# A change to a kernel

A Trainium2 kernel in raw Bass. Each change is traced through the code before it is run; then its result is given, and at the end why.

## The inputs

From the reference program:

~~~python
kernel_name = 'mk_adj_ffn_d1_adj_r2_10da6a'
_drawn_inputs = setup_inputs
def setup_inputs(seed: int=0):
    np.random.seed(seed)
    _w = jnp.asarray
    def _rec_inputs():
        import jax
        import jax.numpy as jnp
        _gk = jax.random.key(seed)
        x = -0.0002928 + 1 * jax.random.normal(jax.random.fold_in(_gk, 1), (128, 64, 128), jnp.float32)
        _a = jax.random.bernoulli(jax.random.fold_in(_gk, 2), 0.125, (64, 64))
        _a = jnp.logical_or(_a, jnp.swapaxes(_a, -1, -2))
        _a = jnp.logical_or(_a, jnp.eye(64, dtype=bool))
        adj = _a.astype(jnp.int32)
        return (x, adj)
    x, adj = _rec_inputs()
    def _L0_gnn_setup():
        import jax, jax.numpy as jnp
        import numpy as np
        ALPHA = 0.2
        key = jax.random.key(seed)
        k1, k2, k3, k4 = jax.random.split(key, 4)
        B, N, Din, Dout = (8, 1024, 128, 128)
        h = jax.random.normal(k1, (B, N, Din), dtype=jnp.float32)
        adj = jax.random.randint(k2, (N, N), 0, 2, dtype=jnp.int32)
        w_bound = float(np.sqrt(6.0 / (Din + Dout)))
        a_bound = float(np.sqrt(6.0 / (2 * Dout + 1)))
        W = jax.random.uniform(k3, (Din, Dout), dtype=jnp.float32, minval=-w_bound, maxval=w_bound)
        a = jax.random.uniform(k4, (2 * Dout, 1), dtype=jnp.float32, minval=-a_bound, maxval=a_bound)
        return {'h': h, 'adj': adj, 'W': W, 'a': a}
    _L0_gnn_all = _L0_gnn_setup()
    _L0_gnn_in = {k: v for k, v in _L0_gnn_all.items() if k in ('W', 'a')}
    del _L0_gnn_all
    def _L0_ffn_setup():
        import jax, jax.numpy as jnp
        import numpy as np
        B, S, D, H, E, K = (8, 4096, 128, 512, 8, 2)
        key = jax.random.key(seed)
        ks = jax.random.split(key, 7)
        s_in = 1.0 / np.sqrt(D)
        s_hid = 1.0 / np.sqrt(H)
        return {'x': jax.random.normal(ks[0], (B, S, D), dtype=jnp.float32), 'Wg': jax.random.uniform(ks[1], (E, D), jnp.float32, -s_in, s_in), 'bg': jax.random.uniform(ks[2], (E,), jnp.float32, -s_in, s_in), 'W1': jax.random.uniform(ks[3], (E, H, D), jnp.float32, -s_in, s_in), 'b1': jax.random.uniform(ks[4], (E, H), jnp.float32, -s_in, s_in), 'W2': jax.random.uniform(ks[5], (E, D, H), jnp.float32, -s_hid, s_hid), 'b2': jax.random.uniform(ks[6], (E, D), jnp.float32, -s_hid, s_hid)}
    _L0_ffn_all = _L0_ffn_setup()
    _L0_ffn_in = {k: v for k, v in _L0_ffn_all.items() if k in ('Wg', 'bg', 'W1', 'b1', 'W2', 'b2')}
    del _L0_ffn_all
    return {'x': x, 'adj': adj, 'L0_gnn_W': _L0_gnn_in['W'], 'L0_gnn_a': _L0_gnn_in['a'], 'L0_ffn_Wg': _L0_ffn_in['Wg'], 'L0_ffn_bg': _L0_ffn_in['bg'], 'L0_ffn_W1': _L0_ffn_in['W1'], 'L0_ffn_b1': _L0_ffn_in['b1'], 'L0_ffn_W2': _L0_ffn_in['W2'], 'L0_ffn_b2': _L0_ffn_in['b2']}
def setup_inputs(seed=0):
    import zlib
    import numpy as np
    out = dict(_drawn_inputs(seed))
    spreads = {}
    factors = {'L0_ffn_b1': 4.006, 'L0_ffn_b2': 3.186}
    for name, (base, spread) in spreads.items():
        noise = np.random.default_rng([zlib.crc32(name.encode()), seed]).standard_normal(out[name].shape)
        drawn = base * np.exp(spread * noise) if base else spread * noise
        out[name] = jnp.asarray(drawn.astype(out[name].dtype))
    for name, factor in factors.items():
        out[name] = (out[name] * factor).astype(out[name].dtype)
    return out
~~~

## The kernel

This version passes the check below. Parts that the changes do not touch are left out, as marked.

~~~python
import concourse.bass as bass
from concourse import mybir
from contextlib import ExitStack
F32 = mybir.dt.float32
F32R = mybir.dt.float32r
BF16 = mybir.dt.bfloat16
I32 = mybir.dt.int32
U32 = mybir.dt.uint32
ALU = mybir.AluOpType
ACT = mybir.ActivationFunctionType
AX = mybir.AxisListType.X
P = 128
NODES = 64
TOKENS = 128 * NODES
D = 128
H = 512
E = 8
SUB = 4
GROUP = SUB * P
GROUPS = TOKENS // GROUP
HC = H // P
WEIGHT, ID = D, D + 1
ROW = D + 2
CAP = TOKENS + GROUP
EPS = 1e-5
SLOPE = 0.2
BATCHES = [slice(0, 1), slice(1, 4), slice(4, 8), slice(8, 12), slice(12, GROUPS)]
BATCH = 4
FULL = TOKENS // GROUP
BUFS = 4
QUADS = 7
STAGES = 5
MASKED = -1e30
META = 4
FIRST = 1
C_IDENT = 0
C_BEFORE = C_IDENT + P
C_EXPERT = C_BEFORE + P
C_BASE = C_EXPERT + 2 * SUB * E
C_TOKEN = C_BASE + SUB * E
C_PAD = C_TOKEN + 2 * SUB
C_FULL = C_PAD + SUB
C_END = C_FULL + FULL
def shape_constants(np):
    c = np.zeros((P, C_END), np.float32)
    c[:, C_IDENT:C_IDENT + P] = np.eye(P)
    c[:, C_BEFORE:C_BEFORE + P] = np.triu(np.ones((P, P)), 1)
    c[:, C_EXPERT:C_BASE] = np.tile(np.arange(E), 2 * SUB)
    c[:, C_BASE:C_TOKEN] = np.tile(np.arange(E) * CAP, SUB)
    for k in range(2):
        c[:, C_TOKEN + k * SUB:C_TOKEN + (k + 1) * SUB] = (np.arange(P)[:, None] * SUB + np.arange(SUB)[None, :]
                                                           + k * TOKENS - GROUP)
    c[:, C_PAD:C_FULL] = 2 * TOKENS + np.arange(P)[:, None] * SUB + np.arange(SUB)[None, :]
    c[:, C_FULL:C_END] = GROUP * (np.arange(FULL) + 1)
    return c
def gnn_moe_kernel(nc, x, adj, w, wt, a, wg_t, bg, w1_t, b1_t, w2_t, b2_t, consts, out):
    ctx = ExitStack()
    with ctx:
        def sb(name, shape, dt=F32):
            return ctx.enter_context(nc.sbuf_tensor(name, shape, dt))
        def sem(name):
            return ctx.enter_context(nc.semaphore(name))
        slots = nc.dram_tensor("expert_slots", [E * CAP, ROW], F32, kind="Internal").ap()
        moe_rows = nc.dram_tensor("moe_rows", [2 * TOKENS + GROUP, D], F32, kind="Internal").ap()
        moe_groups = moe_rows[0:2 * TOKENS, :].rearrange("(k g p s) d -> k g p (s d)", k=2, s=SUB, p=P)
        x_groups = x.rearrange("(g s p) d -> g p s d", s=SUB, p=P)
        out_groups = out.rearrange("(g s p) d -> g p s d", s=SUB, p=P)
# ... lines 68 to 87 left out
        w1_raw = sb("w1_raw", [P, E, H])
        w2_raw = sb("w2_raw", [P, E, HC, D])
        w1_hi = sb("w1_hi", [P, E, H], F32R)
        w1_lo = sb("w1_lo", [P, E, H], F32R)
        w2_hi = sb("w2_hi", [P, E, HC, D], F32R)
        w2_lo = sb("w2_lo", [P, E, HC, D], F32R)
        pad_rows = sb("pad_rows", [P, SUB, ROW])
        x_all = sb("x_all", [P, GROUPS, SUB, D])
# ... lines 96 to 120 left out
        rows = [sb(f"rows{q}", [P, 2, SUB, ROW]) for q in range(2)]
        xn2_t = sb("xn2_t", [P, GROUP])
        logit = sb("logit", [P, SUB, E])
        top = sb("top", [P, SUB, 8])
# ... lines 125 to 133 left out
        rank = sb("rank", [P, SUB, E])
        slot_p = sb("slot_p", [P, 2, SUB, E])
        slot_i = [sb(f"slot_i{q}", [P, 2 * SUB], I32) for q in range(2)]
        token_f = sb("token_f", [P, 2, SUB])
        count_f = sb("count_f", [P, GROUPS + 1, E])
        count_i = sb("count_i", [P, E], I32)
        blocks_f = sb("blocks_f", [P, E])
        blocks_i = sb("blocks_i", [P, E], I32)
        blocks_r = sb("blocks_r", [P, E])
        blocks_m = sb("blocks_m", [P, E])
        ones8 = sb("ones8", [P, E])
        until_f = sb("until_f", [P, E])
        until_i = sb("until_i", [P, E + 3], I32)
        low_f = sb("low_f", [P, 1])
        pairs_f = sb("pairs_f", [P, 1])
        short = sb("short", [P, FULL, 2, GROUPS // 2])
        due_f = sb("due_f", [P, FULL, 2])
        due_i = sb("due_i", [P, FULL, 2], I32)
        xs = sb("xs", [P, SUB, ROW])
        xh = sb("xh", [P, GROUP], F32R)
        xl = sb("xl", [P, GROUP], F32R)
        meta = sb("meta", [P, META, SUB, 2])
        hr = [v[:, :, :].rearrange("p s d -> p (s d)") for v in (z, score, prob, prob_t)]
        hh = sb("hh", [P, HC, GROUP], F32R)
        hl = sb("hl", [P, HC, GROUP], F32R)
        yb = sb("yb", [P, GROUP])
        ys = [hrelu, hexp, u, xr]
        ysi = [sb(f"ysi{b}", [P, SUB], I32) for b in range(BUFS)]
        def moe_in(k, g):
            first, second = ((w1_raw, w2_raw), (w1_hi, w2_hi))[k]
            if g < E:
                return first[:, g, :].bitcast(F32)
            return second[:, g - E, :, :].bitcast(F32).rearrange("p c d -> p (c d)")
        bank = [ctx.enter_context(nc.psum_tensor(f"bank{n}", [P, 512], F32)) for n in range(8)]
        ps_t1, ps_z, ps_wh, ps_tp, ps_av, ps_t3, ps_route, ps_setup = bank
        ps_gate, ps_rank, ps_count = ps_route[:, 0:SUB * E], ps_setup[:, 0:SUB * E], ps_setup[:, 64:64 + E]
        ps_h = bank[0:4]
        ps_x, ps_y, ps_yt = bank[4:7]
        c_w = sem("c_w")
        c_wt = sem("c_wt")
        c_a = sem("c_a")
        c_adj0 = sem("c_adj0")
        c_adj1 = sem("c_adj1")
        c_cst = sem("c_cst")
        c_wg = sem("c_wg")
# ... lines 179 to 238 left out
        rowid_ok = sem("rowid_ok")
        rowx_ok = sem("rowx_ok")
        rowp_ok = sem("rowp_ok")
        rank_ps = sem("rank_ps")
        rank_ok = sem("rank_ok")
        met = sem("met")
        slotp_ok = sem("slotp_ok")
        token_ok = sem("token_ok")
        slot_ok = sem("slot_ok")
        base_ok = sem("base_ok")
        count_ok = sem("count_ok")
        blocks_ok = sem("blocks_ok")
        table_ok = sem("table_ok")
        pads_out = sem("pads_out")
        pad0_out = sem("pad0_out")
        xs_in = sem("xs_in")
        xs_ps = sem("xs_ps")
        xh_ok = sem("xh_ok")
        xl_ok = sem("xl_ok")
        meta_ok = sem("meta_ok")
        h_ps = sem("h_ps")
        r_ok = sem("r_ok")
        hh_even_ok = sem("hh_even_ok")
        hh_odd_ok = sem("hh_odd_ok")
        hl_ok = sem("hl_ok")
# ... lines 264 to 267 left out
        stood = sem("stood")
        sum_ok = sem("sum_ok")
        final_ok = sem("final_ok")
        out_ok = sem("out_ok")
        due_met = sem("due_met")
        moe_got, moe_got1 = ([sem(f"{n}{g}") for g in range(GROUPS)] for n in ("moe_got", "moe_got1_"))
        x_in, rows_out = ([sem(f"{n}{q}") for q in range(2)] for n in ("x_in", "rows_out"))
        scattered = [sem(f"scattered{b}") for b in range(BUFS)]
        def tiles(ap):
            return ap[:, :].rearrange("p (t j) -> p t j", t=SUB)
        def later(n):
            return not isinstance(n, int) or n > 0
        def by_steps(eng, step):
            def at(t):
                step(t, [t - n if 0 <= t - n < GROUPS else None for n in range(STAGES)], t % 2, t // 2)
            for t in range(6):
                at(t)
            with eng.Fori(3, GROUPS // 2) as m:
                for q in range(2):
                    step(2 * m + q, [2 * m + (q - n) for n in range(STAGES)], q, m)
            for t in range(GROUPS, GROUPS + STAGES - 1):
                at(t)
        def block_bounds(eng):
            eng.wait_ge(table_ok, 1)
            return [0] + [eng.value_load(until_i[0:1, e:e + 1], min_val=1, max_val=TOKENS * 2 // GROUP + E)
                          for e in range(E)]
        def pairs_and_rest(eng):
            eng.wait_ge(table_ok, 1)
            return [eng.value_load(until_i[0:1, E + n:E + n + 1], min_val=1, max_val=most) for n, most in ((0, E), (1, 2))]
        def all_sent(eng, pairs, rest):
            for b in range(2):
                eng.wait_ge(scattered[b], pairs * (16 * SUB) + 16 * SUB * QUADS)
            eng.wait_ge(scattered[2], rest * (16 * SUB) + 16 * SUB * QUADS)
            eng.wait_ge(scattered[3], 16 * SUB * (QUADS + 1))
        block = ctx.enter_context(nc.Block())
        @block.sync
        def _(sp):
            sp.dma_start(a_sb[:, :], a).then_inc(c_a, 16)
            sp.dma_start(cst[:, :], consts).then_inc(c_cst, 16)
            sp.dma_start(x_all[:, 0, :, :], x_groups[0]).then_inc(x_in[0], 16)
            sp.dma_start(wt_sb[:, :], wt).then_inc(c_wt, 16)
            sp.wait_ge(int_zeros, 1)
            sp.dma_start(adj_i[0:NODES, 0:NODES], adj).then_inc(c_adj0, 16)
            sp.dma_start(adj_i[NODES:P, NODES:P], adj).then_inc(c_adj1, 16)
            sp.dma_start(w_sb[:, :], w).then_inc(c_w, 16)
            sp.dma_start(x_all[:, 1, :, :], x_groups[1]).then_inc(x_in[1], 16)
            sp.dma_start(wg_sb[:, :], wg_t).then_inc(c_wg, 16)
            sp.dma_start(bg_sb[:, :], bg.partition_broadcast(P)).then_inc(c_bg, 16)
            with sp.Fori(1, GROUPS // 2) as m:
                for q in range(2):
                    sp.wait_ge(x_in[q], 16 * m)
                    sp.dma_start(x_all[:, bass.ds(2 * m + q, 1), :, :],
                                 x_groups[bass.ds(2 * m + q, 1)].rearrange("g p s d -> p g s d")).then_inc(x_in[q], 16)
            sp.dma_start(w1_raw[:, :, :], w1_t).then_inc(c_w1, 16)
            sp.dma_start(w2_raw[:, :, :, :], w2_t).then_inc(c_w2, 16)
            sp.dma_start(b1_sb[:, :, :], b1_t).then_inc(c_b1, 16)
            sp.dma_start(b2_sb[:, :], b2_t).then_inc(c_b2, 16)
            def pass_on(m, q):
                g = 2 * m + q
                xn2_due, sent, passed = [v if isinstance(v, int) else nc.snap(v) for v in
                                         (SUB * g + SUB, 16 * 2 * SUB * m, 32 * g)]
                sp.wait_ge(xn2_ok, xn2_due)
                if later(m):
                    sp.wait_ge(rows_out[q], sent)
                if later(g):
                    sp.wait_ge(rowx_ok, passed)
                for k in range(2):
                    sp.dma_start(rows[q][:, k, :, 0:D], xn2[q][:, :, :]).then_inc(rowx_ok, 16)
# ... lines 336 to 341 left out
            sp.wait_ge(table_ok, 1)
            n = sp.value_load(count_i[0:1, 0:1], min_val=0, max_val=TOKENS)
            sp.dma_start(slots[bass.ds(n, GROUP), :].rearrange("(p s) r -> p s r", s=SUB), pad_rows[:, :, :]).then_inc(pad0_out, 16)
            bounds = block_bounds(sp)
            sp.wait_ge(pad0_out, 16)
            def load_block(first_row, i):
                sp.wait_ge(xs_ps, i + FIRST)
                sp.wait_ge(meta_ok, i + FIRST)
                sp.dma_start(xs[:, :, :], slots[bass.ds(first_row, GROUP), :].rearrange("(p s) r -> p s r", s=SUB)
                             ).then_inc(xs_in, 16)
            with sp.Fori(0, bounds[1]) as i:
                own = nc.s_assert_within(i, 0, FULL - 1, skip_runtime_bounds_check_because="an expert has at most TOKENS tokens")
                for q in range(2):
                    due = sp.value_load(due_i[0:1, bass.ds(own, 1), q], min_val=16 * 2 * SUB, max_val=16 * 2 * SUB * (GROUPS // 2))
                    sp.wait_ge(rows_out[q], due)
                    sp.sem_inc(due_met, 1)
                load_block(own * GROUP, i)
            sp.wait_ge(pads_out, 16 * (E - 1))
            for q in range(2):
                sp.wait_ge(rows_out[q], 16 * 2 * SUB * (GROUPS // 2))
            for e in range(1, E):
                with sp.Fori(bounds[e], bounds[e + 1]) as i:
                    row = nc.s_assert_within((i - bounds[e]) * GROUP + e * CAP, e * CAP, (e + 1) * CAP - GROUP,
                                             skip_runtime_bounds_check_because="an expert has at most TOKENS tokens")
                    load_block(row, i)
            load_block(0, bounds[E])
            pairs, rest = pairs_and_rest(sp)
            below_last = sp.value_load(until_i[0:1, E + 2:E + 3], min_val=16 * SUB * QUADS, max_val=16 * SUB * (QUADS + 2))
            for b in range(2):
                sp.wait_ge(scattered[b], pairs * (16 * SUB) + 16 * SUB * QUADS)
            sp.wait_ge(scattered[2], below_last)
            sp.wait_ge(scattered[3], 16 * SUB * QUADS)
            sp.sem_inc(due_met, 1)
            for g in range(GROUPS):
                sp.dma_start(moe_in(0, g), moe_groups[0, g]).then_inc(moe_got[g], 16)
            all_sent(sp, pairs, rest)
            sp.sem_inc(due_met, 1)
            for g in range(GROUPS):
                sp.dma_start(moe_in(1, g), moe_groups[1, g]).then_inc(moe_got1[g], 16)
            for g in range(GROUPS):
                sp.wait_ge(final_ok, g + 1)
                sp.dma_start(out_groups[g], x_all[:, g, :, :]).then_inc(out_ok, 16)
            sp.wait_ge(out_ok, 16 * GROUPS)
        @block.gpsimd
        def _(pool):
            nc.gpsimd.memset(adj_i[:, :], 0).then_inc(int_zeros, 1)
            nc.gpsimd.memset(minus_half[:, :, :], -0.5)
            nc.gpsimd.memset(pad_rows[:, :, :], 0.0).then_inc(row_zeros, 1)
            pool.wait_ge(c_cst, 16)
            pool.wait_ge(row_zeros, 1)
            nc.gpsimd.tensor_copy(pad_rows[:, :, ID].bitcast(I32), cst[:, C_PAD:C_FULL]).then_inc(pads_ok, 1)
            def first_rstd(b):
                n = BATCHES[b].stop - BATCHES[b].start
                pool.wait_ge(var1_ok, b + 1)
                nc.gpsimd.tensor_tensor(rstd1[:, BATCHES[b], :], var1[:, BATCHES[b], :], minus_half[:, 0:n, :], ALU.pow
                                        ).then_inc(rstd1_ok, 1)
            def step(t, groups, q, m):
                _, _, gx, _, gr = groups
                if isinstance(t, int) and t == 0:
                    first_rstd(0)
                if gx is not None:
                    pool.wait_ge(var2_ok, gx + 1)
                    if later(gx):
                        pool.wait_ge(xn2_ok, SUB * gx)
                    nc.gpsimd.tensor_tensor(rstd2[:, :], var2[:, :], minus_half[:, 0, :], ALU.pow).then_inc(rstd2_ok, 1)
                if isinstance(t, int) and t + 1 < len(BATCHES):
                    first_rstd(t + 1)
                if gr is not None:
                    pool.wait_ge(slot_ok, gr + 1)
                    pool.wait_ge(rowx_ok, 32 * (gr + 1))
                    pool.sem_inc(stood, 1)
                    for k in range(2):
                        for j in range(SUB):
                            nc.gpsimd.indirect_dma_start(
                                out=slots, out_offset=bass.IndirectOffsetOnAxis(
                                    ap=slot_i[q][:, k * SUB + j:k * SUB + j + 1], axis=0),
                                in_=rows[q][:, k, j, :], in_offset=None).then_inc(rows_out[q], 16)
            by_steps(pool, step)
            pairs, rest = pairs_and_rest(pool)
            def send_rows(i, b):
                pool.wait_ge(ys_ok, i + (FIRST + 2))
                pool.sem_inc(stood, 1)
                for t in range(SUB):
                    nc.gpsimd.indirect_dma_start(
                        out=moe_rows, out_offset=bass.IndirectOffsetOnAxis(ap=ysi[b][:, t:t + 1], axis=0),
                        in_=ys[b][:, t, :], in_offset=None).then_inc(scattered[b], 16)
            with pool.Fori(0, QUADS) as m:
                for b in range(BUFS):
                    send_rows(BUFS * m + b, b)
            with pool.Fori(0, pairs) as n:
                for b in range(2):
                    send_rows(2 * n + (BUFS * QUADS + b), b)
            with pool.Fori(0, rest) as r:
                send_rows(2 * pairs + r + BUFS * QUADS, 2)
            send_rows(2 * pairs + rest + BUFS * QUADS, 3)
            all_sent(pool, pairs, rest)
        @block.scalar
        def _(act):
            act.wait_ge(c_cst, 16)
            nc.scalar.copy(act_scratch[:, :], cst[:, 0:1]).then_inc(yb_ok, FIRST)
            def high_halves(e):
                act.wait_ge(c_w1, 16)
                act.wait_ge(c_w2, 16)
                nc.scalar.copy(w1_hi[:, bass.ds(e, 1), :].rearrange("p e h -> p (e h)"),
                               w1_raw[:, bass.ds(e, 1), :].rearrange("p e h -> p (e h)"))
                nc.scalar.copy(w2_hi[:, bass.ds(e, 1), :, :].rearrange("p e c d -> p (e c d)"),
                               w2_raw[:, bass.ds(e, 1), :, :].rearrange("p e c d -> p (e c d)")).then_inc(hi_ok, 1)
            act.wait_ge(wa_ps, 1)
            nc.scalar.copy(w_a[:, :, :], ps_setup[:, 0:2 * P].rearrange("p (k j) -> p k j", k=2)).then_inc(wa_ok, 1)
# ... lines 451 to 508 left out
            by_steps(act, step)
            bounds = block_bounds(act)
            act.wait_ge(c_b1, 16)
            act.wait_ge(c_b2, 16)
            def round_x(i):
                act.wait_ge(xs_ps, i + FIRST + 1)
                nc.scalar.copy(xh[:, :], ps_x[:, :]).then_inc(xh_ok, 1)
            round_x(0)
            act.wait_ge(pads_ok, 1)
            for e in range(1, E):
                n = act.value_load(count_i[0:1, e:e + 1], min_val=0, max_val=TOKENS)
                act.dma_start(slots[bass.ds(n + e * CAP, GROUP), :].rearrange("(p s) r -> p s r", s=SUB),
                              pad_rows[:, :, :]).then_inc(pads_out, 16)
            for e in range(E):
                with act.Fori(bounds[e], bounds[e + 1]) as i:
                    for c in range(HC):
                        act.wait_ge(h_ps, HC * i + (c + 1))
                        nc.scalar.activation(hr[c], ps_h[c][:, :], ACT.Relu, bias=b1_sb[:, e, c:c + 1]
                                             ).then_inc(r_ok, 1)
                        if c % 2:
                            nc.scalar.activation(hh[:, c, :], ps_h[c][:, :], ACT.Relu, bias=b1_sb[:, e, c:c + 1]
                                                 ).then_inc(hh_odd_ok, 1)
                    round_x(i + 1)
                    act.wait_ge(y_ps, i + 1)
                    nc.scalar.activation(yb[:, :], ps_y[:, :], ACT.Identity, bias=b2_sb[:, e:e + 1]
                                         ).then_inc(yb_ok, 1)
        @block.vector
        def _(dve):
            nc.vector.memset(ones_b[:, :], 1.0)
            nc.vector.memset(ones8[:, :], 1.0).then_inc(meta_ok, FIRST)
            nc.vector.memset(yb[:, :], 0.0).then_inc(ys_ok, FIRST + 1)
            nc.vector.memset(meta[:, :, :, :], 0.0)
            nc.vector.memset(count_f[:, 0, :], 0.0).then_inc(start_ok, 1)
            dve.wait_ge(c_cst, 16)
            nc.vector.tensor_copy(ident_b[:, :], ident)
            nc.vector.tensor_copy(before_b[:, :], cst[:, C_BEFORE:C_BEFORE + P])
            nc.vector.tensor_copy(token_f[:, :, :], cst[:, C_TOKEN:C_PAD].rearrange("p (k s) -> p k s", k=2))
            nc.vector.tensor_copy(base[:, :, :], cst[:, C_BASE:C_TOKEN].rearrange("p (t e) -> p t e", t=SUB)).then_inc(base_ok, 1)
            dve.wait_ge(start_ok, 1)
            nc.vector.tensor_copy(meta[:, META - 1, :, 1].bitcast(I32), cst[:, C_PAD:C_FULL])
            dve.wait_ge(c_a, 16)
            for k in range(2):
                last = nc.vector.tensor_scalar(a_rep[:, k, :], ones_b[:, :], a_sb[:, k:k + 1], None, ALU.mult)
            last.then_inc(a_rep_ok, 1)
            dve.wait_ge(c_adj0, 16)
            dve.wait_ge(c_adj1, 16)
            for t in range(SUB):
                last = nc.vector.tensor_scalar(mask_b[:, t, :], adj_i[:, :], 0, MASKED, ALU.is_le, ALU.mult)
            last.then_inc(mask_ok, 1)
            def first_stats(b):
                for g in range(BATCHES[b].start, BATCHES[b].stop):
                    dve.wait_ge(x_in[g % 2], 16 * (g // 2 + 1))
                    for j in range(SUB):
                        last = nc.vector.bn_stats(bn1[:, g - BATCHES[b].start, j, :], x_all[:, g, j, :])
                last.then_inc(stats1_ok, 1)
                dve.wait_ge(stats1_ok, b + 1)
# ... lines 565 to 568 left out
                dve.wait_ge(aggr1_ok, b + 1)
                nc.vector.tensor_scalar(var1[:, BATCHES[b], :], mv1[:, BATCHES[b], :, 1], EPS, None, ALU.add).then_inc(var1_ok, 1)
            def step(t, groups, q, m):
                g0, g1, gx, gl, gr = groups
                if isinstance(t, int) and t == 0:
                    first_stats(0)
                if gr is not None:
                    dve.wait_ge(rank_ps, gr + 1)
                    dve.wait_ge(base_ok, gr + 1)
                    nc.vector.tensor_tensor(rank[:, :, :], ps_rank.rearrange("p (t e) -> p t e", t=SUB),
                                            base[:, :, :], ALU.add).then_inc(rank_ok, 1)
                    nc.vector.tensor_tensor(count_f[:, bass.ds(gr + 1, 1), :].rearrange("p g e -> p (g e)"), ps_count,
                                            count_f[:, bass.ds(gr, 1), :].rearrange("p g e -> p (g e)"), ALU.add
# ... lines 582 to 596 left out
                if gx is not None:
                    dve.wait_ge(hexp_ok, gx + 1)
                    nc.vector.tensor_scalar(u[:, :, :], hexp[:, :, :], 1.0, -1.0, ALU.min, ALU.add).then_inc(u_ok, 1)
                if gx is not None:
                    dve.wait_ge(u_ok, gx + 1)
                    nc.vector.tensor_tensor(x_all[:, bass.ds(gx, 1), :, :].rearrange("p g s d -> p (g s) d"),
                                            xr[:, :, :], u[:, :, :], ALU.add).then_inc(x2_ok, 1)
                if gr is not None:
                    dve.wait_ge(slotp_ok, gr + 1)
                    if later(m - 2):
                        dve.wait_ge(rows_out[q], 16 * 2 * SUB * (m - 2))
                    with nc.allow_low_precision(reason="one term of a sum is a slot's number, the others are zero"):
                        nc.vector.tensor_reduce(slot_i[q][:, :], slot_p[:, :, :, :].rearrange("p k t e -> p (k t) e"),
                                                AX, ALU.add).then_inc(slot_ok, 1)
                if gx is not None:
                    dve.wait_ge(x2_ok, gx + 1)
# ... lines 613 to 616 left out
                if g1 is not None:
                    dve.wait_ge(score_ok, g1 + 1)
                    nc.vector.tensor_reduce(smax[:, :], score[:, :, :], AX, ALU.max).then_inc(max_ok, 1)
                for j in range(SUB):
                    if gx is not None:
# ... lines 622 to 624 left out
                    if j == 0 and g1 is not None:
                        dve.wait_ge(max_ok, g1 + 1)
                        nc.vector.tensor_scalar(neg_max[:, :], smax[:, :], -1.0, None, ALU.mult).then_inc(neg_ok, 1)
                if gx is not None:
                    dve.wait_ge(stats2_ok, gx + 1)
                if gl is not None:
                    if later(gl):
                        dve.wait_ge(rowid_ok, gl)
                        dve.wait_ge(token_ok, gl)
                    nc.vector.tensor_scalar(token_f[:, :, :], token_f[:, :, :], float(GROUP), None, ALU.add).then_inc(token_ok, 1)
                if gx is not None:
                    for j in range(SUB):
                        last = nc.vector.bn_aggr(mv2[:, j, :], bn2[:, j, :])
                    last.then_inc(aggr2_ok, 1)
                if gx is not None:
                    dve.wait_ge(aggr2_ok, gx + 1)
                    nc.vector.tensor_scalar(var2[:, :], mv2[:, :, 1], EPS, None, ALU.add).then_inc(var2_ok, 1)
                if g0 is not None:
                    if not later(t - 6):
# ... lines 644 to 651 left out
                if gl is not None:
# ... lines 653 to 655 left out
                    nc.vector.tensor_tensor(logit[:, :, :], ps_gate.rearrange("p (t e) -> p t e", t=SUB),
                                            bg_sb[:, None, :].to_broadcast([P, SUB, E]), ALU.add).then_inc(logit_ok, 1)
                    dve.wait_ge(logit_ok, gl + 1)
                    dve.sem_inc(met, 1)
# ... lines 660 to 662 left out
                    dve.wait_ge(top_ok, gl + 1)
                    nc.vector.tensor_tensor(gap[:, :], top[:, :, 1], top[:, :, 0], ALU.subtract).then_inc(gap_ok, 1)
                    for j in range(SUB):
                        last = nc.vector.max_index(top_i[:, j, :], top[:, j, :], logit[:, j, :])
# ... lines 667 to 693 left out
                if gl is not None:
                    dve.wait_ge(gape_ok, gl + 1)
                    nc.vector.tensor_scalar(gap_1[:, :], gap_e[:, :], 1.0, None, ALU.add).then_inc(gap1_ok, 1)
                if gl is not None:
                    if later(m + (q - 2)):
# ... lines 699 to 708 left out
                    nc.vector.scalar_tensor_tensor(rows[1 - q][:, 1, :, ID].bitcast(I32), above[:, :], -float(TOKENS), token_f[:, 1, :],
                                                   ALU.mult, ALU.add).then_inc(rowid_ok, 1)
                if isinstance(t, int) and t + 1 < len(BATCHES):
                    first_stats(t + 1)
# ... lines 713 to 716 left out
            def low_halves(e):
                dve.wait_ge(hi_ok, e + 1)
                for lo, raw, hi in ((w1_lo[:, bass.ds(e, 1), :], w1_raw[:, bass.ds(e, 1), :], w1_hi[:, bass.ds(e, 1), :]),
                                    (w2_lo[:, bass.ds(e, 1), :, :], w2_raw[:, bass.ds(e, 1), :, :],
                                     w2_hi[:, bass.ds(e, 1), :, :])):
                    flat = "p e h -> p (e h)" if raw is not None and len(raw.shape) == 3 else "p e c d -> p (e c d)"
                    last = nc.vector.tensor_tensor(lo.rearrange(flat), raw.rearrange(flat), hi.rearrange(flat).bitcast(F32),
                                                   ALU.subtract)
                last.then_inc(lo_ok, 1)
            by_steps(dve, step)
            dve.wait_ge(count_ok, GROUPS)
            nc.vector.tensor_copy(count_i[:, :], count_f[:, GROUPS, :])
            nc.vector.tensor_scalar(blocks_f[:, :], count_f[:, GROUPS, :], float(GROUP - 1), 1.0 / GROUP, ALU.add, ALU.mult
                                    ).then_inc(blocks_ok, 1)
            dve.wait_ge(blocks_ok, 1)
            nc.vector.tensor_scalar(blocks_i[:, :], blocks_f[:, :], 0.5 - 0.5 / GROUP, None, ALU.subtract).then_inc(blocks_ok, 1)
            dve.wait_ge(blocks_ok, 2)
            nc.vector.tensor_copy(blocks_r[:, :], blocks_i[:, :]).then_inc(blocks_ok, 1)
            dve.wait_ge(blocks_ok, 3)
            nc.vector.tensor_scalar(blocks_m[:, :], blocks_r[:, :], 1.0, None, ALU.max).then_inc(blocks_ok, 1)
            dve.wait_ge(blocks_ok, 4)
            nc.vector.tensor_tensor_scan(until_f[:, :], ones8[:, :], blocks_m[:, :], 0.0, ALU.mult, ALU.add).then_inc(blocks_ok, 1)
            dve.wait_ge(blocks_ok, 5)
            nc.vector.tensor_copy(until_i[:, 0:E], until_f[:, :])
            nc.vector.tensor_scalar(until_i[:, E:E + 1], until_f[:, E - 1:E], 0.5, 0.75 - FULL, ALU.mult, ALU.add
                                    ).then_inc(blocks_ok, 1)
            dve.wait_ge(blocks_ok, 6)
            nc.vector.tensor_copy(pairs_f[:, :], until_i[:, E:E + 1]).then_inc(blocks_ok, 1)
            nc.vector.tensor_tensor(short[:, :, :, :], cst[:, C_FULL:C_END][:, :, None, None].to_broadcast([P, FULL, 2, GROUPS // 2]),
                                    count_f[:, 0:GROUPS, 0].rearrange("p (m q) -> p q m", q=2)[:, None, :, :]
                                    .to_broadcast([P, FULL, 2, GROUPS // 2]), ALU.is_gt).then_inc(blocks_ok, 1)
            dve.wait_ge(blocks_ok, 7)
            nc.vector.scalar_tensor_tensor(blocks_f[:, 0:1], pairs_f[:, :], -2.0, until_f[:, E - 1:E], ALU.mult, ALU.add
                                           ).then_inc(blocks_ok, 1)
            nc.vector.scalar_tensor_tensor(low_f[:, :], pairs_f[:, :], -2.0, until_f[:, E - 2:E - 1], ALU.mult, ALU.add
                                           ).then_inc(blocks_ok, 1)
            dve.wait_ge(blocks_ok, 9)
            nc.vector.tensor_reduce(due_f[:, :, :], short[:, :, :, :], AX, ALU.add).then_inc(blocks_ok, 1)
            dve.wait_ge(blocks_ok, 10)
            nc.vector.tensor_scalar(low_f[:, :], low_f[:, :], float(QUADS - BUFS * QUADS), float(QUADS), ALU.add, ALU.max
                                    ).then_inc(blocks_ok, 1)
            nc.vector.tensor_scalar(until_i[:, E + 1:E + 2], blocks_f[:, 0:1], float(BUFS * QUADS + 1), None, ALU.subtract)
            dve.wait_ge(blocks_ok, 12)
            nc.vector.tensor_scalar(until_i[:, E + 2:E + 3], low_f[:, :], 16.0 * SUB, None, ALU.mult)
            nc.vector.tensor_scalar(due_i[:, :, :], due_f[:, :, :], 16.0 * 2 * SUB, 16.0 * 2 * SUB, ALU.mult, ALU.max
                                    ).then_inc(table_ok, 1)
            pairs, rest = pairs_and_rest(dve)
            def low_x(i):
                dve.wait_ge(xh_ok, i + 1)
                nc.vector.tensor_tensor(xl[:, :], ps_x[:, :], xh[:, :].bitcast(F32), ALU.subtract).then_inc(xl_ok, 1)
            def keep_meta(i):
                dve.wait_ge(xs_in, 16 * (i + 1))
                nc.vector.tensor_copy(meta[:, bass.ds(i & (META - 1), 1), :, :].rearrange("p n t k -> p (n t) k"),
                                      xs[:, :, WEIGHT:ROW]).then_inc(meta_ok, 1)
            def weigh(i, b, sent):
                kept = (i + META) & (META - 1)
                dve.wait_ge(meta_ok, i + FIRST + 1)
                dve.wait_ge(yt_ps, i + 2)
                if later(sent):
                    dve.wait_ge(scattered[b], sent * (16 * SUB))
                nc.vector.tensor_tensor(ys[b][:, :, :], tiles(ps_yt), meta[:, bass.ds(kept, 1), :, 0].rearrange("p n t -> p (n t)")
                                        [:, :, None].to_broadcast([P, SUB, D]), ALU.mult)
                nc.vector.tensor_copy(ysi[b][:, :], meta[:, bass.ds(kept, 1), :, 1].rearrange("p n t -> p (n t)").bitcast(I32)
                                      ).then_inc(ys_ok, 1)
            def halve_hidden(i):
                dve.wait_ge(ys_ok, i + FIRST)
                for c in range(HC):
                    if c % 2 == 0:
                        dve.wait_ge(r_ok, HC * i + (c + 1))
                        nc.vector.tensor_copy(hh[:, c, :], hr[c]).then_inc(hh_even_ok, 1)
                    if c == 0:
                        keep_meta(i + 1)
                    if c % 2 == 0:
                        dve.wait_ge(hh_even_ok, HC // 2 * i + (c // 2 + 1))
                    else:
                        dve.wait_ge(hh_odd_ok, HC // 2 * i + (c // 2 + 1))
                    nc.vector.tensor_tensor(hl[:, c, :], hr[c], hh[:, c, :].bitcast(F32), ALU.subtract
                                            ).then_inc(hl_ok, 1)
                low_x(i + 1)
            def turn(i, b, sent):
                halve_hidden(i + 1)
                weigh(i, b, sent)
            keep_meta(0)
            low_x(0)
            halve_hidden(0)
            for b in range(BUFS):
                turn(b, b, 0)
            with dve.Fori(1, QUADS) as m:
                for b in range(BUFS):
                    turn(BUFS * m + b, b, m)
            with dve.Fori(0, pairs) as n:
                for b in range(2):
                    turn(2 * n + (BUFS * QUADS + b), b, n + QUADS)
            with dve.Fori(0, rest) as r:
                turn(2 * pairs + r + BUFS * QUADS, 2, r + QUADS)
            weigh(2 * pairs + rest + BUFS * QUADS, 3, QUADS)
            for g in range(GROUPS):
                dve.wait_ge(moe_got[g], 16)
                x2 = x_all[:, g, :, :].rearrange("p s d -> p (s d)")
                nc.vector.tensor_tensor(x2, x2, moe_in(0, g), ALU.add).then_inc(sum_ok, 1)
            for g in range(GROUPS):
                dve.wait_ge(moe_got1[g], 16)
                dve.wait_ge(sum_ok, g + 1)
                x2 = x_all[:, g, :, :].rearrange("p s d -> p (s d)")
                nc.vector.tensor_tensor(x2, x2, moe_in(1, g), ALU.add).then_inc(final_ok, 1)
        @block.tensor
        def _(pe):
            pe.wait_ge(c_cst, 16)
            pe.wait_ge(c_wt, 16)
            pe.wait_ge(a_rep_ok, 1)
            nc.tensor.matmul(ps_setup[:, 0:P], wt_sb[:, :], a_rep[:, 0, :], start=True, stop=True).then_inc(xs_ps, FIRST)
            nc.tensor.matmul(ps_setup[:, P:2 * P], wt_sb[:, :], a_rep[:, 1, :], start=True, stop=True).then_inc(wa_ps, 1)
            def step(t, groups, q, m):
                g0, g1, gx, gl, _ = groups
                if g1 is not None:
# ... lines 832 to 904 left out
            def transpose_x(i):
                pe.wait_ge(xs_in, 16 * (i + 1))
                for t in range(SUB):
                    last = nc.tensor.transpose(ps_x[:, t * P:(t + 1) * P], xs[:, t, 0:D], ident)
                last.then_inc(xs_ps, 1)
            def transpose_y(i):
                pe.wait_ge(yb_ok, i + (FIRST + 1))
                pe.wait_ge(ys_ok, i + (1 + FIRST))
                for t in range(SUB):
                    last = nc.tensor.transpose(ps_yt[:, t * D:(t + 1) * D], yb[:, t * P:(t + 1) * P], ident)
                last.then_inc(yt_ps, 1)
# ... lines 916 to 941 left out
def kernel(x, adj, L0_gnn_W, L0_gnn_a, L0_ffn_Wg, L0_ffn_bg, L0_ffn_W1, L0_ffn_b1, L0_ffn_W2, L0_ffn_b2):
# ... lines 943 to 945 left out
    def laid(v):
        return np.ascontiguousarray(v)
# ... lines 948 to 963 left out
    aps = {n: nc.dram_tensor(n, v.shape, mybir.dt.from_np(v.dtype), kind="ExternalInput").ap() for n, v in arrays.items()}
    out = nc.dram_tensor("out", (TOKENS, D), F32, kind="ExternalOutput").ap()
# ... lines 966 to 969 left out
~~~

## The check

Each version is built for the chip and then run in the instruction-level simulator with its race detector on. The run must end, and the outputs must be finite and agree with the reference within bounds. A version can fail by a data race, a semaphore race, a deadlock, NaN or inf, wrong values, a read of memory that it has not written, or a refusal by the build. The simulator fills memory that was never written with NaN and refuses most reads of bytes that still belong to an earlier tile.

## Change 1, to the kernel above

~~~diff
--- before.py
+++ after.py
@@ -29,6 +29,8 @@
 FULL = TOKENS // GROUP
 BUFS = 4
 QUADS = 7
+POOL_SUMS = 4
+EARLY_SUMS = 6
 STAGES = 5
 MASKED = -1e30
 META = 4
@@ -143,8 +145,9 @@
         blocks_m = sb("blocks_m", [P, E])
         ones8 = sb("ones8", [P, E])
         until_f = sb("until_f", [P, E])
-        until_i = sb("until_i", [P, E + 3], I32)
-        low_f = sb("low_f", [P, 1])
+        until_i = sb("until_i", [P, E + 2], I32)
+        late_f = sb("late_f", [P, GROUPS // 2 - 1])
+        late_i = sb("late_i", [P, GROUPS // 2 - 1], I32)
         pairs_f = sb("pairs_f", [P, 1])
         short = sb("short", [P, FULL, 2, GROUPS // 2])
         due_f = sb("due_f", [P, FULL, 2])
@@ -160,10 +163,9 @@
         ys = [hrelu, hexp, u, xr]
         ysi = [sb(f"ysi{b}", [P, SUB], I32) for b in range(BUFS)]
         def moe_in(k, g):
-            first, second = ((w1_raw, w2_raw), (w1_hi, w2_hi))[k]
-            if g < E:
-                return first[:, g, :].bitcast(F32)
-            return second[:, g - E, :, :].bitcast(F32).rearrange("p c d -> p (c d)")
+            free = E if k == 0 else E - 1
+            home = ((w1_raw, w2_raw), (w1_hi, w1_lo, w2_hi))[k][g // free][:, g % free]
+            return home.bitcast(F32) if len(home.shape) == 2 else home.bitcast(F32).rearrange("p c d -> p (c d)")
         bank = [ctx.enter_context(nc.psum_tensor(f"bank{n}", [P, 512], F32)) for n in range(8)]
         ps_t1, ps_z, ps_wh, ps_tp, ps_av, ps_t3, ps_route, ps_setup = bank
         ps_gate, ps_rank, ps_count = ps_route[:, 0:SUB * E], ps_setup[:, 0:SUB * E], ps_setup[:, 64:64 + E]
@@ -248,6 +250,9 @@
         base_ok = sem("base_ok")
         count_ok = sem("count_ok")
         blocks_ok = sem("blocks_ok")
+        late_ok = sem("late_ok")
+        landed = sem("landed")
+        pool_sum_ok = sem("pool_sum_ok")
         table_ok = sem("table_ok")
         pads_out = sem("pads_out")
         pad0_out = sem("pad0_out")
@@ -364,24 +369,23 @@
                     row = nc.s_assert_within((i - bounds[e]) * GROUP + e * CAP, e * CAP, (e + 1) * CAP - GROUP,
                                              skip_runtime_bounds_check_because="an expert has at most TOKENS tokens")
                     load_block(row, i)
-            load_block(0, bounds[E])
-            pairs, rest = pairs_and_rest(sp)
-            below_last = sp.value_load(until_i[0:1, E + 2:E + 3], min_val=16 * SUB * QUADS, max_val=16 * SUB * (QUADS + 2))
-            for b in range(2):
-                sp.wait_ge(scattered[b], pairs * (16 * SUB) + 16 * SUB * QUADS)
-            sp.wait_ge(scattered[2], below_last)
-            sp.wait_ge(scattered[3], 16 * SUB * QUADS)
+            sp.wait_ge(xs_in, bounds[E] * 16)
+            sp.sem_inc(xs_in, 16)
+            def read_plane(k, g):
+                sp.dma_start(moe_in(k, g), moe_groups[k, g]).then_inc((moe_got, moe_got1)[k][g], 16)
+            sp.wait_ge(landed, bounds[E - 1])
             sp.sem_inc(due_met, 1)
             for g in range(GROUPS):
-                sp.dma_start(moe_in(0, g), moe_groups[0, g]).then_inc(moe_got[g], 16)
-            all_sent(sp, pairs, rest)
-            sp.sem_inc(due_met, 1)
-            for g in range(GROUPS):
-                sp.dma_start(moe_in(1, g), moe_groups[1, g]).then_inc(moe_got1[g], 16)
-            for g in range(GROUPS):
-                sp.wait_ge(final_ok, g + 1)
-                sp.dma_start(out_groups[g], x_all[:, g, :, :]).then_inc(out_ok, 16)
-            sp.wait_ge(out_ok, 16 * GROUPS)
+                read_plane(0, g)
+            sp.wait_ge(late_ok, 4)
+            for h in range(GROUPS // 2):
+                due = bounds[E]
+                if h < GROUPS // 2 - 1:
+                    due = sp.value_load(late_i[0:1, h:h + 1], min_val=E - 1, max_val=TOKENS * 2 // GROUP + E)
+                sp.wait_ge(landed, due)
+                sp.sem_inc(due_met, 1)
+                for g in (2 * h, 2 * h + 1):
+                    read_plane(1, g)
         @block.gpsimd
         def _(pool):
             nc.gpsimd.memset(adj_i[:, :], 0).then_inc(int_zeros, 1)
@@ -425,16 +429,32 @@
                     nc.gpsimd.indirect_dma_start(
                         out=moe_rows, out_offset=bass.IndirectOffsetOnAxis(ap=ysi[b][:, t:t + 1], axis=0),
                         in_=ys[b][:, t, :], in_offset=None).then_inc(scattered[b], 16)
+            def land(b, sent):
+                pool.wait_ge(scattered[b], sent * (16 * SUB))
+                pool.sem_inc(landed, 1)
+            def pool_sum(g):
+                pool.wait_ge(moe_got[g], 16)
+                x2 = x_all[:, g, :, :].rearrange("p s d -> p (s d)")
+                nc.gpsimd.tensor_tensor(x2, x2, moe_in(0, g), ALU.add).then_inc(pool_sum_ok, 1)
             with pool.Fori(0, QUADS) as m:
                 for b in range(BUFS):
                     send_rows(BUFS * m + b, b)
+            for b in range(BUFS):
+                pool.wait_ge(scattered[b], QUADS * (16 * SUB))
+            pool.sem_inc(landed, BUFS * QUADS)
             with pool.Fori(0, pairs) as n:
                 for b in range(2):
                     send_rows(2 * n + (BUFS * QUADS + b), b)
+                for b in range(2):
+                    land(b, n + (QUADS + 1))
             with pool.Fori(0, rest) as r:
                 send_rows(2 * pairs + r + BUFS * QUADS, 2)
+                land(2, r + (QUADS + 1))
             send_rows(2 * pairs + rest + BUFS * QUADS, 3)
-            all_sent(pool, pairs, rest)
+            pool_sum(GROUPS - POOL_SUMS)
+            land(3, QUADS + 1)
+            for g in range(GROUPS - POOL_SUMS + 1, GROUPS):
+                pool_sum(g)
         @block.scalar
         def _(act):
             act.wait_ge(c_cst, 16)
@@ -532,6 +552,10 @@
                     act.wait_ge(y_ps, i + 1)
                     nc.scalar.activation(yb[:, :], ps_y[:, :], ACT.Identity, bias=b2_sb[:, e:e + 1]
                                          ).then_inc(yb_ok, 1)
+            for g in range(GROUPS):
+                act.wait_ge(final_ok, g + 1)
+                act.dma_start(out_groups[g], x_all[:, g, :, :]).then_inc(out_ok, 16)
+            act.wait_ge(out_ok, 16 * GROUPS)
         @block.vector
         def _(dve):
             nc.vector.memset(ones_b[:, :], 1.0)
@@ -748,16 +772,10 @@
             dve.wait_ge(blocks_ok, 7)
             nc.vector.scalar_tensor_tensor(blocks_f[:, 0:1], pairs_f[:, :], -2.0, until_f[:, E - 1:E], ALU.mult, ALU.add
                                            ).then_inc(blocks_ok, 1)
-            nc.vector.scalar_tensor_tensor(low_f[:, :], pairs_f[:, :], -2.0, until_f[:, E - 2:E - 1], ALU.mult, ALU.add
-                                           ).then_inc(blocks_ok, 1)
+            dve.wait_ge(blocks_ok, 8)
+            nc.vector.tensor_reduce(due_f[:, :, :], short[:, :, :, :], AX, ALU.add).then_inc(blocks_ok, 1)
             dve.wait_ge(blocks_ok, 9)
-            nc.vector.tensor_reduce(due_f[:, :, :], short[:, :, :, :], AX, ALU.add).then_inc(blocks_ok, 1)
-            dve.wait_ge(blocks_ok, 10)
-            nc.vector.tensor_scalar(low_f[:, :], low_f[:, :], float(QUADS - BUFS * QUADS), float(QUADS), ALU.add, ALU.max
-                                    ).then_inc(blocks_ok, 1)
             nc.vector.tensor_scalar(until_i[:, E + 1:E + 2], blocks_f[:, 0:1], float(BUFS * QUADS + 1), None, ALU.subtract)
-            dve.wait_ge(blocks_ok, 12)
-            nc.vector.tensor_scalar(until_i[:, E + 2:E + 3], low_f[:, :], 16.0 * SUB, None, ALU.mult)
             nc.vector.tensor_scalar(due_i[:, :, :], due_f[:, :, :], 16.0 * 2 * SUB, 16.0 * 2 * SUB, ALU.mult, ALU.max
                                     ).then_inc(table_ok, 1)
             pairs, rest = pairs_and_rest(dve)
@@ -796,6 +814,15 @@
             def turn(i, b, sent):
                 halve_hidden(i + 1)
                 weigh(i, b, sent)
+            nc.vector.tensor_scalar(late_f[:, :], count_f[:, 2:GROUPS:2, E - 1], float(GROUP - 1), 1.0 / GROUP, ALU.add, ALU.mult
+                                    ).then_inc(late_ok, 1)
+            dve.wait_ge(late_ok, 1)
+            nc.vector.tensor_scalar(late_i[:, :], late_f[:, :], 0.5 - 0.5 / GROUP, None, ALU.subtract).then_inc(late_ok, 1)
+            dve.wait_ge(late_ok, 2)
+            nc.vector.tensor_copy(late_f[:, :], late_i[:, :]).then_inc(late_ok, 1)
+            dve.wait_ge(late_ok, 3)
+            nc.vector.tensor_tensor(late_i[:, :], late_f[:, :], until_f[:, E - 2:E - 1].to_broadcast([P, GROUPS // 2 - 1]), ALU.add
+                                    ).then_inc(late_ok, 1)
             keep_meta(0)
             low_x(0)
             halve_hidden(0)
@@ -809,14 +836,21 @@
                     turn(2 * n + (BUFS * QUADS + b), b, n + QUADS)
             with dve.Fori(0, rest) as r:
                 turn(2 * pairs + r + BUFS * QUADS, 2, r + QUADS)
-            weigh(2 * pairs + rest + BUFS * QUADS, 3, QUADS)
-            for g in range(GROUPS):
+            def low_sum(g):
                 dve.wait_ge(moe_got[g], 16)
                 x2 = x_all[:, g, :, :].rearrange("p s d -> p (s d)")
                 nc.vector.tensor_tensor(x2, x2, moe_in(0, g), ALU.add).then_inc(sum_ok, 1)
+            for g in range(EARLY_SUMS):
+                low_sum(g)
+            weigh(2 * pairs + rest + BUFS * QUADS, 3, QUADS)
+            for g in range(EARLY_SUMS, GROUPS - POOL_SUMS):
+                low_sum(g)
             for g in range(GROUPS):
                 dve.wait_ge(moe_got1[g], 16)
-                dve.wait_ge(sum_ok, g + 1)
+                if g < GROUPS - POOL_SUMS:
+                    dve.wait_ge(sum_ok, g + 1)
+                else:
+                    dve.wait_ge(pool_sum_ok, g - (GROUPS - POOL_SUMS) + 1)
                 x2 = x_all[:, g, :, :].rearrange("p s d -> p (s d)")
                 nc.vector.tensor_tensor(x2, x2, moe_in(1, g), ALU.add).then_inc(final_ok, 1)
         @block.tensor
~~~

### Trace

1. Hunks in order.
- Constants `POOL_SUMS = 4`, `EARLY_SUMS = 6`.
- `until_i` shrinks to E+2; `low_f` goes; `late_f`, `late_i` [P,7] come.
- `moe_in(1, g)` moves to slots 0..6 of `w1_hi`, `w1_lo`, `w2_hi`; plane 0 keeps `w1_raw`, `w2_raw`.
- New semaphores `late_ok`, `landed`, `pool_sum_ok`.
- SP: the last `load_block` becomes a wait and `sem_inc` on `xs_in`; plane reads wait on `landed`; the stores leave.
- Pool: `land`, `pool_sum` come; `all_sent` goes.
- ACT: takes the stores of `x_all`.
- DVE: the `blocks_ok` chain shortens; a `late_ok` chain comes; six sums move before the last `weigh`.

2. Counts. Let T = `bounds[E]`, L = `bounds[E-1]`, block j scattered by `send_rows(j)`. The last index is 2·pairs+rest+28 = T−1. With T = 36: 0.5·36+0.75−16 = 2.75 rounds to pairs = 3, rest = 36−6−29 = 1. The 16384 rows give about 2048 per expert, 4 or 5 blocks each, so T lies in 32..40.
`landed` becomes 28 after `wait_ge(scattered[b], QUADS * 64)`, then 29, 30 with sent = 8 (blocks 28, 29), up to 34 after n = 2, 35 after block 34, 36 after `land(3, 8)`. So `landed >= n` means blocks 0..n−1 have landed, and the total is T.

3. `blocks_ok`. Increments: 1 to 5, 6 (`until_i[E]`), 7 (`pairs_f`), 8 (`short`), 9 (`blocks_f[0:1]`), 10 (`due_f`). The reduce waits for 8, which covers `short`. The next wait is 9, which covers `blocks_f[0:1]` for `until_i[E+1]`. Does it cover `due_f`? No: `due_f` is increment 10. The old code waited 12 before `tensor_scalar(due_i, due_f, ...)`, at a point where `due_f` was increment 11. Now the sequence is: `tensor_reduce(due_f)`, `wait_ge(blocks_ok, 9)`, `tensor_scalar(until_i[E+1])`, `tensor_scalar(due_i, due_f)`. No wait on the producer's increment stands between the write of `due_f` and its read.

4. Is that read ordered otherwise? The Trainium skill, "VectorE: DVE Perf Modes", states that the pipeline drain does not make a same-engine read-after-write safe. It also reports that one intervening DVE op removed the stale read on the chip, and one op intervenes here. That is a measurement of silicon, not a synchronisation. The passing code guards every such DVE chain with a wait, such as `wait_ge(blocks_ok, 7)` for `pairs_f` with `short` in between. The final wait was lowered from 12 of 12 to a count one short of the total 10. The access pair on `due_f` has no semaphore edge on any schedule, so it is an unordered read-after-write in SBUF.

5. Recount, as the finding rests on it. `blocks_f` (1), `blocks_i` (2), `blocks_r` (3), `blocks_m` (4), `until_f` (5), `until_i[E]` (6), `pairs_f` (7), `short` (8). In the old code: `blocks_f` (9), `low_f` (10), wait 9, `due_f` (11), wait 10, `low_f` (12), wait 12. In the new code: `blocks_f` (9), wait 8, `due_f` (10), wait 9, and no later wait. The count holds, and `due_f` stays unguarded.

6. `late_ok` chain. Each step waits for 1, 2, 3 in turn; SP waits for 4 before `value_load(late_i)`. `count_f` is covered by `count_ok`, `until_f` by `blocks_ok` 5. `count_f[:, 2:16:2, 7]` has 7 entries, the expert-7 counts after groups 1, 3, …, 13. `late_i[h]` = L + ceil(count/512), at least L ≥ 7 = `min_val`. Ranks rise with group, so plane-1 rows of groups 2h, 2h+1 lie in blocks below `late_i[h]`. The last line reads f32 and writes I32 on DVE, which is legal as the other table lines do.

7. DRAM overlap on `moe_rows`. Plane 0 is read at `landed >= L`, as the old `below_last` intended, provided plane 0 holds the lower expert; the `above` lines are left out. Plane-1 reads run while later indirect scatters to `moe_rows` are in flight. These write rows of later groups, or pad rows from 2·TOKENS, so the bytes are disjoint. Does a block hold both a group ≤ 2h+1 row and lie at or above `late_i[h]`? The ceiling excludes it.

8. New homes. k = 1, free = 7: g = 0..6 in `w1_hi[:, 0..6]`, g = 7..13 in `w1_lo[:, 0..6]`, g = 14, 15 in `w2_hi[:, 0..1]`; expert 7's weights are spared. PE's last reads of experts 0..6 belong to blocks below L. The chain is PE matmul → `y_ps` → `yb_ok` → `yt_ps` → `ys_ok` → scatter → `landed`, and every due is at least L. The matmul lines are left out, so the first link rests on `act.wait_ge(y_ps, i + 1)`. Each home is 512 f32, matching `moe_groups`; `bitcast(F32)` avoids a cast on HWDGE.

9. `xs_in`. Real loads number T, value 16T. SP waits 16T, then adds 16, which meets `keep_meta(T)` and `transpose_x(T)` at 16(T+1). They re-read block T−1 in `xs`, which nothing rewrites. The increment follows SP's own wait, so 16(T+1) is met by that increment only. The removed waits on `xs_ps` and `meta_ok` guarded a write that no longer happens.

10. Deadlock among early sums. `low_sum(0..5)` before `weigh(T−1)` needs `moe_got`, hence `landed >= L`. Expert 7 is never a token's lower expert but has about 2048 rows, so L ≤ T−4 in practice; even L = T−1 needs only blocks up to T−2, already weighed. `pool_sum(12)` needs the same reads and precedes `land(3)`; no cycle forms. In the pairs loop Pool sends blocks 28, 29, then lands them; DVE's `weigh(30)` waits `scattered[0] >= 8·64`, supplied by that send.

11. Sums. DVE handles groups 0..11 with `sum_ok` 1..12; Pool handles 12..15 with `pool_sum_ok` 1..4, and the final add waits g−11. Pool's operands are SBUF, which is legal. Pool's read of `x_all[g]`, written under `x2_ok`, is ordered through `slot_ok` and the later chain. The four Pool adds touch different groups. ACT stores group g after `final_ok >= g+1` and waits for 256 on `out_ok`.

12. `due_met` increments come from SP alone and no printed line waits on it. `landed` increments come from Pool in sequencer order, with jumps of 28 then 1, so each wait value is met by one determined increment.

13. Weighing. The expected first fault is the read of `due_f` by `tensor_scalar(due_i, ...)` without a wait for `blocks_ok` 10. It is present on every schedule and arrives before the expert phase, ahead of the plane-1 overlap on `moe_rows`, which is only a possible concern and closes by disjoint rows. The doubt is the intervening DVE op, which may count as order. The forecast is a data race.

Verdict before the run: it fails with a data race (chance of passing: 22 in 100).

### Result

The version failed with a data race.

~~~text
RaceCondition: Single-core race (core 0)
READ(due_f) without proper synchronization with prior op WRITE(due_f) which is DVE instruction #913, but this READ is only synchronized with DVE instructions through #912.
Prior Instruction I-3122 : DVE TensorReduce wait:S[blocks_ok]>=8 out=[dt.float32@due_f_set:[[32, 128], [1, 32]]] in=[dt.float32@short_set:[[256, 128], [8, 32], [1, 8]]] op=AluOpType.add axis=AxisListType.X  update:S[blocks_ok]++1
Current Instruction I-3125 : DVE TensorScalarPtr out=[dt.int32@due_i_set:[[32, 128], [1, 32]]] in=[dt.float32@due_f_set:[[32, 128], [1, 32]], 128, 128] op0=AluOpType.mult reverse0=False op1=AluOpType.max reverse1=False apply_transpose=False is_tensor_scalar_addr=False is_scalar_tensor_tensor=False is_tensor_tensor_scan=False negate_second_output=False  update:S[table_ok]++1
~~~

## Trying a fix

Steps 3 to 5 found it: DVE #913 is I-3122, whose `blocks_ok` increment is number 10, and the wait for 9 synchronises I-3125 only through #912. Raising that wait to 10 covers both `blocks_f` and `due_f`; the printed `late_ok` waits need no such mending.

~~~diff
--- before.py
+++ after.py
@@ -775,5 +775,5 @@
             dve.wait_ge(blocks_ok, 8)
             nc.vector.tensor_reduce(due_f[:, :, :], short[:, :, :, :], AX, ALU.add).then_inc(blocks_ok, 1)
-            dve.wait_ge(blocks_ok, 9)
+            dve.wait_ge(blocks_ok, 10)
             nc.vector.tensor_scalar(until_i[:, E + 1:E + 2], blocks_f[:, 0:1], float(BUFS * QUADS + 1), None, ALU.subtract)
             nc.vector.tensor_scalar(due_i[:, :, :], due_f[:, :, :], 16.0 * 2 * SUB, 16.0 * 2 * SUB, ALU.mult, ALU.max
~~~

The ten increments all precede the raised wait in DVE's program, so it cannot deadlock, and `due_f` is then complete before `due_i` reads it. The remaining risk lies behind the first fault: the `landed` counts, plane-1 reads beside scatters still in flight, and the reuse of `w1_hi`, `w1_lo` and `w2_hi` have not yet been shown by a run. Their counts recompute correctly from the printed lines, which favours a pass. Chance of passing: 85 in 100.

The patched version passed the check.

The run confirms the patched version under the simulator's race detector; it was not run on a chip. The patch cures the fault: count 10 includes the reduce's own increment, and the early sums, new homes and moved stores all stay. It orders one op more than the fault needs: the `until_i[:, E + 1:E + 2]` op, which needs only count 9, now waits for the reduce too. A separate wait placed just before `due_i` would avoid that.

## Why change 1 failed

The rule comes from the message: a DVE read of an earlier DVE result needs a wait that reaches the writing instruction or an explicit drain; program order does not count. Before the change, `dve.wait_ge(blocks_ok, 12)` protected the read. The Trainium skill, "VectorE: DVE Perf Modes", measured that one intervening DVE op removed the stale read; the check gives the one-element `until_i` op no such credit, so harm on a chip is unsettled.

The trace in hindsight. The forecast was right. Steps 3 to 5 decided it. Step 4's claim that the passing code "guards every such DVE chain with a wait" holds for the printed table lines: the original reduce, for one, read `short`, increment 8, after `wait_ge(blocks_ok, 9)`. Steps 7 and 8 rested partly on left-out lines (`above`, the matmuls), and so did the try where it says that the counts for the plane-1 reads and the reused homes recompute from the printed lines. The message settles the doubt of step 13: the intervening op is not counted as order. The patched version keeps the plane-1 reads of `moe_rows` beside later scatters, the new homes and the early sums, so the simulator accepted them together; no run tested one of them alone.

To carry over. When instructions are removed from a same-engine chain that counts on one semaphore, renumber every increment and check that each read still follows a wait at or above its producer's number, or another wait that orders it after the producer; a removed wait may have covered a second producer besides the deleted one.
